# A change to a kernel

A Trainium2 kernel in raw Bass. Each change is traced through the code before it is run; then its result is given, and at the end why.

## The inputs

From the reference program:

~~~python
kernel_name = 'mk_recurrent_d2_jaxref_r8_273d60'
~~~

The reference program's inputs, by name, type and shape:

~~~text
L0_attn_x: float32 [2, 1024, 128]
L0_attn_w_qkv: float32 [128, 3072]
L0_attn_b_qkv: float32 [3072]
L0_attn_w_out: float32 [1024, 128]
L0_attn_b_out: float32 [128]
L0_ffn_router_w: float32 [128, 16]
L0_ffn_router_bias: float32 [16]
L0_ffn_expert_gate_w: float32 [15, 128, 64]
L0_ffn_expert_up_w: float32 [15, 128, 64]
L0_ffn_expert_down_w: float32 [15, 64, 128]
L0_ffn_conv_w: float32 [64, 128, 3]
L0_ffn_shared_up_w: float32 [128, 64]
L0_ffn_shared_down_w: float32 [64, 128]
L1_attn_gamma: float32 [128]
L1_attn_w_qkv: float32 [128, 3072]
L1_attn_w_out: float32 [1024, 128]
L1_ffn_w1_w: float32 [512, 128]
L1_ffn_w1_s: float32 [512]
L1_ffn_w2_w: float32 [512, 128]
L1_ffn_w2_s: float32 [512]
L1_ffn_h1_w: float32 [512, 512]
L1_ffn_h1_s: float32 [512]
L1_ffn_h2_w: float32 [512, 512]
L1_ffn_h2_s: float32 [512]
L1_ffn_w3_w: float32 [128, 512]
L1_ffn_w3_s: float32 [128]
~~~

## The kernel

This version passes the check below. Parts that the changes do not touch are left out, as marked.

~~~python
import math
from contextlib import ExitStack
import concourse.bass as bass
from concourse import mybir
F32 = mybir.dt.float32
F32R = mybir.dt.float32r
ACT = mybir.ActivationFunctionType
ALU = mybir.AluOpType
AX_X = mybir.AxisListType.X
P = 128
SEQS, LEN = 2, 1024
TOKENS = SEQS * LEN
CH = 512
CHUNKS = TOKENS // CH
HALVES = LEN // CH
HEADS, HD = 16, 64
PAIRS = HEADS // 2
STEPS = SEQS * PAIRS
KT = LEN // P
TT = CH // P
# ... lines 21 to 23 left out
HID = 512
HT = HID // P
# ... lines 26 to 34 left out
KB = 1024
W_QK = 2 * P
# ... lines 37 to 40 left out
    def sb(self, name, shape, dt=F32):
        return self.ctx.enter_context(self.nc.sbuf_tensor(self.tag + name, shape, dt))
# ... lines 43 to 51 left out
        self.nc, self.at, self.tag = nc, -(-start // 32) * 32, tag
    def sb(self, name, shape, dt=F32):
        t = self.nc.alloc_sbuf_tensor_at(self.tag + name, shape, dt, offset=self.at)
        self.at += -(-4 * math.prod(shape[1:]) // 32) * 32
        return t
# ... lines 57 to 60 left out
def load_queries(act, a, w, s_bq):
    for s in range(SEQS):
        rows = slice(HD * s, HD * s + HD)
        for odd in range(2):
            of = slice(HD * odd, HD * odd + HD)
# ... lines 66 to 74 left out
def first_norm(nc, c, a, x, xn, eps, weights_t, moe_raw, moe_w, sel_raw, sel, w, room, at, banks,
# ... lines 76 to 100 left out
        at.sem(n) for n in ("s_ident", "s_cols", "s_wq", "s_wo0", "s_mask0", "s_bq", "s_bk", "s_bv", "s_pos", "s_l", "s_raw"))
# ... lines 102 to 105 left out
        at.sem(n) for n in ("s_logits", "s_lg", "s_whi0", "s_parts", "s_route", "s_rex", "s_turn", "s_wt", "s_pad"))
    ORDER = [half + seq * HALVES for half in range(HALVES) for seq in range(SEQS)]
    E = slice(0, EXPERTS)
    SPLIT = (1, 3, 5, 7, 9, 11, 13, 14)
    PARTS = len(SPLIT)
# ... lines 111 to 119 left out
    TILES = (slice(0, 1), slice(1, TT))
    bank = [banks[:, n, :] for n in (6, 7)]
# ... lines 122 to 126 left out
    def sync(sp):
        tokens = a["x"].rearrange("k (s n) -> k s n", s=SEQS)
# ... lines 129 to 195 left out
    def tensor(pe, i):
        if i not in MEAN and i != VAR and i not in SPREAD and i != LOGITS and i not in TURNED:
            return
        if i == 0:
            pe.wait_ge(s_cur, 1)
        elif i == 1:
            bank_free(pe, 0)
        else:
            pe.wait_ge(s_oc, 2 * (i - 2) + 1)
        if i in MEAN:
            tensor_mean(pe, MEAN[i], bank[0])
        elif i == VAR:
            for p in (2, 3):
                tensor_var(pe, p, bank[0][:, p % 2 * TT:p % 2 * TT + TT])
        elif i in SPREAD:
            pe.wait_ge(s_rs, 3)
            tensor_spread(pe, SPREAD[i], bank[0])
        elif i == LOGITS:
            pe.wait_ge(s_l, 32)
            pe.wait_ge(s_cur, CHUNKS)
            for t in range(ALL):
                first = HALO + t % TT * P
                mm = pe.matmul(bank[0][:, t * EXPERTS:(t + 1) * EXPERTS], xn[:, t // TT, first:first + P], rw[:, :],
                               start=True, stop=True)
            mm.then_inc(s_logits, 1)
        else:
            pe.wait_ge(s_route, ROUTE["lo"])
            k = TURNED[i]
            for t in range(TT):
                mm = pe.transpose(bank[0][:, tile(t)], cm[:, k * TT + t, :], c.ident[:, :])
            mm.then_inc(s_turn, 1)
    def bank_free(pe, i):
        if i in MEAN:
            pe.wait_ge(s_cen, MEAN[i] + 1)
        elif i == VAR:
            pe.wait_ge(s_sd, 3)
        elif i in SPREAD:
            pe.wait_ge(s_cur, SPREAD[i] + 1)
        elif i == LOGITS:
            pe.wait_ge(s_lg, 1)
        elif i in TURNED:
            pe.wait_ge(s_wt, TURNED[i] + 1)
# ... lines 238 to 249 left out
    def scalar(act, i):
# ... lines 251 to 259 left out
        elif i in TURNED:
            k = TURNED[i]
            act.wait_ge(s_turn, k + 1)
            act.activation(weights_t[:, k, :], bank[0], ACT.Copy).then_inc(s_wt, 1)
    def vector_centre(dve, p):
        dve.wait_ge(s_mean, p + 1)
        dve.wait_ge(s_cur, 2)
        dve.tensor_tensor(centred[:, p % 2, :], x[:, ORDER[p], :], bank[0], ALU.subtract).then_inc(s_cen, 1)
    def vector_norm(dve, p):
        dve.wait_ge(s_spread, p + 1)
        dve.tensor_tensor(xn[:, ORDER[p], HALO:], centred[:, p % 2, :], bank[0], ALU.mult).then_inc(s_cur, 1)
# ... lines 271 to 278 left out
    def vector_inverse(dve, p):
        dve.wait_ge(s_sd, p + 1)
        dve.reciprocal(inverse[:, :, TILES[p]], norm[:, :, TILES[p]]).then_inc(s_rs, 1)
# ... lines 282 to 285 left out
    def vector_end(dve, i):
# ... lines 287 to 293 left out
        elif i == LOGITS:
            dve.wait_ge(s_logits, 1)
            dve.tensor_tensor(lg[:, :, :], bank[0][:, 0:ALL * EXPERTS].rearrange("r (k t n) -> r k (t n)", k=CHUNKS, n=EXPERTS),
                              rb[:, :, :].rearrange("p t n -> p (t n)").unsqueeze(1).to_broadcast([P, CHUNKS, TT * EXPERTS]),
                              ALU.add).then_inc(s_lg, 1)
    def vector(dve, i):
# ... lines 300 to 304 left out
        elif i == LOGITS + 2:
# ... lines 306 to 311 left out
            dve.tensor_tensor(pr[:, :, E], ex[:, :, :], wide(rsm), ALU.mult).then_inc(s_route, 1)
# ... lines 313 to 325 left out
        elif i == LOGITS + 4:
            dve.reduce_sum(two[:, :], m8[:, :, 0:2], AX_X).then_inc(s_route, 1)
            dve.wait_ge(s_route, ROUTE["two"])
            dve.tensor_scalar(two_eps[:, :], two[:, :], 1e-6, None, ALU.add).then_inc(s_route, 1)
# ... lines 330 to 333 left out
            dve.tensor_tensor(wt[:, :, :], mask[:, :, :], pr[:, :, E], ALU.mult).then_inc(s_route, 1)
        elif i == LOGITS + 5:
            dve.wait_ge(s_route, ROUTE["wt"])
            dve.tensor_tensor(cw[:, :, :], wt[:, :, :], wide(rtwo), ALU.mult).then_inc(s_route, 1)
# ... lines 338 to 343 left out
    def gpsimd_begin(pool):
        pool.memset(c.mean[:, :], 1.0 / P)
        pool.memset(eps[:, :], LN_EPS).then_inc(s_fill, 1)
# ... lines 347 to 370 left out
    s.sync, s.bank_free = sync, bank_free
# ... lines 372 to 377 left out
    s.s_cols, s.s_parts, s.PARTS = s_cols, s_parts, PARTS
    return s
def head_attention(nc, c, xn, w, f, room, at, banks, s_oc):
    s = Const()
    BLK = 128
    BLOCKS = LEN // BLK
    GROUPS, G = 8, 8
    TURN = GROUPS * G
# ... lines 386 to 410 left out
    s_score, s_mul, s_red, s_vt, s_vtc, s_wide, s_o = (
        at.sem(n) for n in ("s_score", "s_mul", "s_red", "s_vt", "s_vtc", "s_wide", "s_o"))
    s_top, s_sub, s_ex, s_sum, s_rec, s_prob, s_pt, s_ptc, s_y, s_yc = (
        at.sem(n) for n in ("s_top", "s_sub", "s_ex", "s_sum", "s_rec", "s_prob", "s_pt", "s_ptc", "s_y", "s_yc"))
# ... lines 415 to 424 left out
    def tensor_project(pe, b, u):
        n = b * UNITS + u
        if u == 0 and b in (0, 1, TT):
            pe.wait_ge(f.s_cur, {0: 1, 1: 2, TT: CHUNKS}[b])
# ... lines 429 to 452 left out
    def tensor_scores(pe, i, half):
# ... lines 454 to 459 left out
        if half == 1 and i >= 1:
            pe.wait_ge(s_mul, 2 * i)
            if i >= 2:
                pe.wait_ge(s_ptc, i - 1)
        for g in range(GROUPS // 2):
            of = i % 2 * GROUPS + half * GROUPS // 2 + g
# ... lines 466 to 469 left out
    def tensor_values(pe, i, half):
        if half == 0:
            if i % 2 == 0:
                pe.wait_ge(s_vo, (i // 2 + 1) * QU)
            pe.wait_ge(s_mul, 2 * i + 1)
# ... lines 475 to 477 left out
    def tensor_turn(pe, n):
        pe.wait_ge(s_prob, n + 1)
        pe.wait_ge(s_mul, 2 * min(n + 2, TURNS))
# ... lines 481 to 517 left out
    def tensor(pe, i):
        tensor_scores(pe, i, 0)
        tensor_scores(pe, i, 1)
        for b, u in units(i, (0, 1)):
            tensor_project(pe, b, u)
        for quarter in range(4):
            if i >= 2:
                tensor_out(pe, i - 2, quarter // 2, quarter % 2)
            for b, u in units(i, (2 + quarter,)):
                tensor_project(pe, b, u)
        tensor_values(pe, i, 0)
        tensor_values(pe, i, 1)
        if i >= 1:
            tensor_turn(pe, i - 1)
        f.tensor(pe, i)
        if i >= 2:
            tensor_y(pe, i - 2)
# ... lines 535 to 555 left out
    def vector_same(dve, i, half):
        dve.wait_ge(s_score, 2 * i + half + 1)
        dve.tensor_tensor(sm[half][:, :, :, :], s_ps[half][:, :, :].rearrange("r s (g h t) -> r (s g) h t", g=GROUPS // 2, t=G),
                          same[:, :, :].unsqueeze(1).to_broadcast([P, SEQS * GROUPS // 2, HEADS, G]), ALU.mult)\
           .then_inc(s_mul, 1)
    def vector_reduce(dve, i, half):
        dve.wait_ge(s_mul, 2 * i + half + 1)
        if i >= 2:
            dve.wait_ge(s_sub, i - 1)
        of = slice(half * GROUPS // 2, half * GROUPS // 2 + GROUPS // 2)
# ... lines 566 to 581 left out
    def vector(dve, i):
        n = i - 1
        vector_same(dve, i, 0)
        vector_same(dve, i, 1)
        for b, u in units(i, (0, 1)):
            vector_project(dve, b, u)
        if 0 <= n:
            dve.wait_ge(s_ex, n + 1)
            dve.reduce_sum(total[n % 2][:, :, :], by_group(ex[n % 2]), AX_X).then_inc(s_sum, 1)
            dve.wait_ge(s_sum, n + 1)
            dve.reciprocal(rtotal[n % 2][:, :, :], total[n % 2][:, :, :]).then_inc(s_rec, 1)
        for b, u in units(i, (2, 3, 4) if i % 2 else ()):
            vector_project(dve, b, u)
        vector_reduce(dve, i, 0)
        for b, u in units(i, (5,) if i % 2 else ()):
            vector_project(dve, b, u)
        vector_reduce(dve, i, 1)
        dve.wait_ge(s_red, 2 * i + 2)
        dve.reduce_max(top[i % 2][:, :, :], by_group(sc[i % 2]), AX_X).then_inc(s_top, 1)
        f.vector(dve, i)
        for b, u in units(i, () if i % 2 else (4, 5)):
            vector_project(dve, b, u)
        f.vector_end(dve, i)
    def vector_last(dve):
        n = TURNS - 1
        dve.wait_ge(s_top, n + 1)
        dve.tensor_tensor(ex[n % 2][:, :, :, :], sc[n % 2][:, :, :, :], over_heads(top[n % 2]), ALU.subtract)\
           .then_inc(s_sub, 1)
        dve.wait_ge(s_ex, n + 1)
        dve.reduce_sum(total[n % 2][:, :, :], by_group(ex[n % 2]), AX_X).then_inc(s_sum, 1)
        dve.wait_ge(s_sum, n + 1)
        dve.reciprocal(rtotal[n % 2][:, :, :], total[n % 2][:, :, :]).then_inc(s_rec, 1)
        dve.wait_ge(s_rec, n + 1)
        dve.wait_ge(s_pt, n - 1)
        dve.tensor_tensor(prob[n % 2][:, :, :, :], ex[n % 2][:, :, :, :], over_heads(rtotal[n % 2]), ALU.mult)\
           .then_inc(s_prob, 1)
# ... lines 618 to 641 left out
    def scalar_exp(act, n):
        act.wait_ge(s_sub, n + 1)
        act.activation(ex[n % 2][:, :, :, :], ex[n % 2][:, :, :, :], ACT.Exp, scale=SCALE).then_inc(s_ex, 1)
# ... lines 645 to 649 left out
    def scalar_y(act, n):
        act.wait_ge(s_y, n + 1)
        tokens = c.y[:, :].rearrange("r (s b o g t) -> r s b o g t", s=SEQS, t=G, g=GROUPS, o=BLK // TURN)
# ... lines 653 to 675 left out
    def gpsimd_keys(pool, b, j):
# ... lines 677 to 681 left out
        pool.tensor_tensor(kb[:, heads, :], w.pos[:, b * BLK:b * BLK + BLK].unsqueeze(1).to_broadcast([P, UNIT, BLK]),
                           w.bk[:, heads].unsqueeze(2).to_broadcast([P, UNIT, BLK]), ALU.add).then_inc(s_kb, 1)
# ... lines 684 to 718 left out
    s.vector_begin, s.vector, s.vector_last = vector_begin, vector, vector_last
# ... lines 720 to 725 left out
def experts(nc, c, f, head, x, xn, xr, xr_hi, xr_lo, eps, weights_t, moe_w, sel, at, only, keep):
    s = Const()
    banks = at.banks(*((n, [P, CH]) for n in ("g_ps0", "u_ps0", "g_ps1", "u_ps1", "w_ps0", "w_ps1", "y_ps", "n_ps")))
    g_ps, u_ps, w_ps = ([banks[i][:, :] for i in of] for of in ((0, 2), (1, 3), (4, 5)))
    y_ps, n_ps = (t[:, :] for t in banks[6:])
    x_hi, x_lo = ([only.sb(f"xm_{part}{i}", [P, HALO + CH], F32R) for i in range(2)] for part in ("hi", "lo"))
    sg, su = ([only.sb(f"{n}{i}", [P, CH]) for i in range(2)] for n in ("sg", "su"))
# ... lines 733 to 739 stand in the diff
    s_g, s_u, s_w, s_sg, s_su, s_h, s_hhi, s_hlo, s_y = (
        at.sem(n) for n in ("s_g", "s_u", "s_w", "s_sg", "s_su", "s_h", "s_hhi", "s_hlo", "s_y"))
    s_xhi, s_xlo, s_w8, s_own, s_sum, s_gate, s_gated, s_new = (
        at.sem(n) for n in ("s_xhi", "s_xlo", "s_w8", "s_own", "s_sum", "s_gate", "s_gated", "s_new"))
    s_mean, s_cen, s_sq, s_var, s_sd, s_rs, s_spread, s_xn = (
        at.sem(n) for n in ("s_mean", "s_cen", "s_sq", "s_var", "s_sd", "s_rs", "s_spread", "s_xn"))
    s_rsq, s_rvar, s_rsd, s_rclip, s_rrs, s_rspread, s_xr, s_xrhi, s_xrlo = (
        at.sem(n) for n in ("s_rsq", "s_rvar", "s_rsd", "s_rclip", "s_rrs", "s_rspread", "s_xr", "s_xrhi", "s_xrlo"))
    s_gcol = at.sem("s_gcol")
    ALL = CHUNKS * EPAIRS
    LAST = CHUNKS - 1
    NORMS = ("sum", "gate", "gated", "new", "mean", "cen", "sq", "var", "sd", "rs", "spread", "xn",
             "rsq", "rvar", "rsd", "rclip", "rrs", "rspread", "xr", "xr_hi", "xr_lo")
    NORMS_AT = ((), (0, 3), (3, 4), (4, 7), (7, 10), (10, 13), (13, 17), (17, 21))
    def norms(n):
        if n < EPAIRS or n >= ALL:
            return 0, ()
        return n // EPAIRS - 1, NORMS[slice(*NORMS_AT[n % EPAIRS])] if n % EPAIRS else ()
    def gates(kn):
        return (n_ps, n_ps) if kn < LAST else (gate[:, :], new[:, :])
# ... lines 760 to 792 left out
    def scalar_norm(act, kn, name):
        if name == "gate":
# ... lines 795 to 799 left out
            act.activation(gates(kn)[0], res[:, :], ACT.Silu).then_inc(s_gate, 1)
# ... lines 801 to 803 left out
        elif name == "sd":
            act.wait_ge(s_var, kn + 1)
            act.activation(norm[:, :], n_ps[:, 0:TT], ACT.Sqrt, bias=eps[:, :]).then_inc(s_sd, 1)
# ... lines 807 to 815 left out
    def vector_norm(dve, kn, name):
        if name == "sum":
            dve.wait_ge(s_y, (kn + 1) * EPAIRS)
            dve.wait_ge(s_own, kn + 1)
            dve.tensor_tensor(res[:, :], own[:, :], y_ps, ALU.add).then_inc(s_sum, 1)
        elif name == "gated":
            dve.wait_ge(s_gate, kn + 1)
            dve.scalar_tensor_tensor(out=gates(kn)[1], in0=c.y[:, kn * CH:kn * CH + CH], scalar=c.cols[:, 0:1],
                                     in1=gates(kn)[0], op0=ALU.add, op1=ALU.mult).then_inc(s_gated, 1)
        elif name == "new":
            dve.wait_ge(s_gated, kn + 1)
            dve.tensor_tensor(x[:, kn, :], x[:, kn, :], gates(kn)[1], ALU.add).then_inc(s_new, 1)
# ... lines 828 to 833 left out
        elif name == "xn":
            dve.wait_ge(s_spread, kn + 1)
            dve.tensor_tensor(xn[:, kn, now], centred[:, :], n_ps, ALU.mult).then_inc(s_xn, 1)
# ... lines 837 to 842 left out
        elif name == "xr":
            dve.wait_ge(s_gcol, 1)
            dve.wait_ge(s_rspread, kn + 1)
            dve.scalar_tensor_tensor(out=xr[:, kn, :], in0=xn[:, kn, now], scalar=gcol[:, :], in1=n_ps,
                                     op0=ALU.mult, op1=ALU.mult).then_inc(s_xr, 1)
# ... lines 848 to 851 left out
    def tensor_gates(pe, n):
        def product(to, w, e, k, cut, first, last):
            hi, lo = hi_lo(w, e)
            pe.matmul(to, hi, x_hi[k % 2][:, cut], start=first, stop=False)
            pe.matmul(to, lo, x_hi[k % 2][:, cut], start=False, stop=False)
            return pe.matmul(to, hi, x_lo[k % 2][:, cut], start=False, stop=last)
# ... lines 858 to 860 left out
        if n == 0:
            pe.wait_ge(f.s_parts, f.PARTS)
# ... lines 863 to 866 left out
        mm = product(g_ps[n % 2], "wg", e, k, now, True, e < EPAIRS - 1)
# ... lines 868 to 873 left out
        product(u_ps[n % 2], "wu", e, k, now, True, True).then_inc(s_u, 1)
# ... lines 875 to 883 left out
    def tensor(pe, n):
        k, e = n // EPAIRS, n % EPAIRS
        after_y = e == 0 and k
        if n < ALL:
            tensor_gates(pe, n)
            if not after_y:
                tensor_weights(pe, n)
        t = n - 2
        if 0 <= t < ALL:
            k_y, e_y = t // EPAIRS, t % EPAIRS
            if t == 0:
                pe.wait_ge(head.s_oc, 2 * head.TURNS - 1)
            if e_y == 0 and k_y:
                pe.wait_ge(s_sum, k_y)
            pe.wait_ge(s_hlo, t + 1)
            hi, lo = hi_lo("wd", e_y)
            r = t % RING
            pe.matmul(y_ps, hi, h_hi[r][:, :], start=e_y == 0, stop=False)
            pe.matmul(y_ps, lo, h_hi[r][:, :], start=False, stop=False)
            pe.matmul(y_ps, hi, h_lo[r][:, :], start=False, stop=e_y == EPAIRS - 1).then_inc(s_y, 1)
        if n < ALL and after_y:
            tensor_weights(pe, n)
        kn, names = norms(n)
        for name in names:
            tensor_norm(pe, kn, name)
        if n < ALL and e == EPAIRS - 1:
            pe.wait_ge(s_h, n)
            pe.matmul(w_ps[0], sel[:, EPAIRS * P:], weights_t[:, k, :], start=True, stop=True).then_inc(s_w8, 1)
    def scalar_x(act):
        act.activation(x_hi[0][:, :], xn[:, 0, :], ACT.Copy).then_inc(s_xhi, 1)
    def scalar(act, n):
        k, e = n // EPAIRS, n % EPAIRS
        if n < ALL:
# ... lines 917 to 919 left out
            act.activation(sg[n % 2][:, :], g_ps[n % 2], ACT.Silu).then_inc(s_sg, 1)
# ... lines 921 to 934 left out
    def vector_x(dve):
        dve.wait_ge(s_xhi, 1)
        dve.tensor_tensor(x_lo[0][:, :], xn[:, 0, :], x_hi[0][:, :].bitcast(F32), ALU.subtract).then_inc(s_xlo, 1)
    def vector(dve, n):
        k, e = n // EPAIRS, n % EPAIRS
        if n == 0:
            dve.wait_ge(f.s_cols, 16)
            dve.tensor_scalar(gcol[:, :], c.cols[:, 1:2], 1.0, float(P) ** 0.5, ALU.add, ALU.mult).then_inc(s_gcol, 1)
        dve.wait_ge(s_u, n + 1)
        dve.wait_ge(s_sg, n + 1)
        dve.tensor_tensor(su[n % 2][:, :], sg[n % 2][:, :], u_ps[n % 2], ALU.mult).then_inc(s_su, 1)
        if n >= RING:
            dve.wait_ge(s_hlo, n - RING + 1)
        dve.wait_ge(s_w, n + 1)
        dve.wait_ge(s_su, n + 1)
        dve.tensor_tensor(h[n % RING][:, :], su[n % 2][:, :], w_ps[n % 2], ALU.mult).then_inc(s_h, 1)
        if e == EPAIRS - 1:
            if k:
                dve.wait_ge(s_sum, k)
            dve.wait_ge(s_w8, k + 1)
            dve.tensor_tensor(own[:, :], xn[:, k, now], w_ps[0], ALU.mult).then_inc(s_own, 1)
        kn, names = norms(n)
        for name in names:
            vector_norm(dve, kn, name)
    def gpsimd(pool, n):
# ... lines 960 to 967 left out
        if e == 2 and k + 1 < CHUNKS:
            pool.wait_ge(s_xhi, k + 2)
            pool.tensor_tensor(x_lo[(k + 1) % 2][:, :], xn[:, k + 1, :], x_hi[(k + 1) % 2][:, :].bitcast(F32),
                               ALU.subtract).then_inc(s_xlo, 1)
    s.ALL = ALL
# ... lines 973 to 979 stand in the diff
def second_attention(nc, c, head, e, a, xr, xr_hi, xr_lo, early, pairs, late, at):
    s = Const()
    w_raw = early.sb("w_raw", [P, PAIRS, W_V])
# ... lines 983 to 988 left out
    w_hi, w_lo = (pairs.sb(n, [P, PAIRS, W_QK], F32R) for n in ("w_hi", "w_lo"))
# ... lines 990 to 1005 left out
        at.sem(n) for n in ("s_fill", "s_rowfill", "s_w1", "s_wo", "s_whi1", "s_wlo"))
# ... lines 1007 to 1009 left out
    s_v, s_den, s_osum, s_rcp, s_on, s_out = (
        at.sem(n) for n in ("s_v", "s_den", "s_osum", "s_rcp", "s_on", "s_out"))
    s_qhi, s_lo, s_khi, s_kall, s_d = (at.sem(n) for n in ("s_qhi", "s_lo", "s_khi", "s_kall", "s_d"))
# ... lines 1013 to 1093 left out
    def bank_free(pe, turn):
        if turn == 0:
            pe.wait_ge(e.s_xr, LAST)
            return
        unit_out(pe, *pj_uses[turn - 1])
    def unit_out(pe, q, u):
        if u[0] == "max":
            pe.wait_ge(s_mxr, all_out[q, u[1]])
        elif u[0] == "qk":
            _, t, half = u
            pe.wait_ge(s_d if t else s_lo, 2 * q + half + 1)
# ... lines 1105 to 1110 left out
        elif u[0] == "out":
            pe.wait_ge(s_out, 2 * q + u[1] + 1)
        elif u[1] == "var":
            pe.wait_ge(e.s_sd, CHUNKS)
        elif u[1] == "spread":
            pe.wait_ge(e.s_xn, CHUNKS)
        elif u[1] == "rvar":
            pe.wait_ge(e.s_rsd, CHUNKS)
        else:
            pe.wait_ge(e.s_xr, CHUNKS)
# ... lines 1121 to 1174 left out
    def tensor_maxima(pe, q, n):
# ... lines 1176 to 1180 left out
        if q == 0 and n < 3:
            if n == 0:
                pe.wait_ge(e.s_h, e.ALL)
                pe.wait_ge(e.s_own, CHUNKS)
            elif n == 2:
                pe.wait_ge(s_lo, 1)
# ... lines 1187 to 1228 left out
    def tensor_outputs(pe, m, slot):
# ... lines 1230 to 1232 left out
        if j == 0:
            if m or half:
                pe.wait_ge(s_osum, 2 * m + half)
            else:
                pe.wait_ge(e.s_cen, CHUNKS)
# ... lines 1238 to 1260 left out
    def tensor(pe, m, b):
        first, second = maximum(m, b, 0), maximum(m, b, 1)
        begin = (m, b) == (0, 0)
        if first and not begin:
            tensor_maxima(pe, *first)
        if m < STEPS:
            if begin:
                pe.wait_ge(s_fill, 2)
            tensor_scores(pe, m, 2 * b)
            tensor_scores(pe, m, 2 * b + 1)
        if begin:
            tensor_maxima(pe, *first)
        elif second:
            tensor_maxima(pe, *second)
        if before(m, b):
            tensor_unit(pe, *before(m, b))
        if begin:
            tensor_maxima(pe, *second)
        last = 16 * m + 2 * b - 2
        if 0 <= last < 16 * STEPS:
            tensor_outputs(pe, last // 16, last % 16)
            tensor_outputs(pe, last // 16, last % 16 + 1)
        if after(m, b):
            tensor_unit(pe, *after(m, b))
        for q, u in norm_at(m, b):
            if u[1] != "mean":
                bank_free(pe, turn_of[q, u])
            e.tensor_norm(pe, LAST, u[1])
    def scalar_split(act, p):
        act.wait_ge(s_w, 16 * PAIRS)
        act.activation(w_hi[:, p, :], w_raw[:, p, 0:W_QK], ACT.Copy).then_inc(s_whi, 1)
# ... lines 1292 to 1345 left out
    def scalar(act, m, b):
        if m < STEPS:
            for slot in (2 * b, 2 * b + 1):
# ... lines 1349 to 1354 left out
                act.activation(prob[:, n % RING, :, :], st_ps[:, slot % 2, :, :], ACT.Exp, scale=SCALE).then_inc(s_exp, 1)
# ... lines 1356 to 1378 left out
    def vector_split(dve, p):
        dve.wait_ge(s_whi, p + 1)
        dve.tensor_tensor(w_lo[:, p, :], w_raw[:, p, 0:W_QK], w_hi[:, p, :].bitcast(F32), ALU.subtract).then_inc(s_wlo, 1)
    def vector_low(dve, q, u):
        _, t, half = u
        whole = unit_bank(q, u)
        if t == 0:
            dve.wait_ge(s_qhi, 2 * q + half + 1)
            dve.tensor_tensor(q_lo[q % 2][:, half_of(half)], whole, q_hi[q % 2][:, half_of(half)].bitcast(F32),
                              ALU.subtract).then_inc(s_lo, 1)
# ... lines 1389 to 1395 left out
    def vector_spread_max(dve, q, u):
        half = u[1]
        dve.wait_ge(s_pj, count_of[q, u])
        dve.tensor_tensor(q_max[:, half_of(half)].rearrange("p (i n) -> p i n", i=TT),
                          unit_bank(q, u)[:, 0:P].unsqueeze(1).to_broadcast([P, TT, P]),
                          diag[:, half_of(half)].rearrange("p (i n) -> p i n", i=TT), ALU.mult).then_inc(s_max, 1)
    def vector_add_out(dve, q, u):
        half = u[1]
        if q % PAIRS:
            dve.wait_ge(s_out, 2 * (q - 1) + half + 1)
        dve.wait_ge(s_pj, count_of[q, u])
        y = c.y[:, q // PAIRS * LEN + half * CH:q // PAIRS * LEN + half * CH + CH]
        if q % PAIRS:
            dve.tensor_tensor(y, pj_ps[:, :], y, ALU.add).then_inc(s_out, 1)
        else:
            dve.tensor_copy(y, pj_ps[:, :]).then_inc(s_out, 1)
# ... lines 1412 to 1434 left out
    def vector_normalize(dve, q, half):
# ... lines 1436 to 1439 left out
        dve.tensor_tensor(o_n[:, half, :], o_sum[:, half, :], rden[:, half, :], ALU.mult).then_inc(s_on, 1)
# ... lines 1441 to 1458 left out
    def vector(dve, m, b):
        first, second = maximum(m, b, 0), maximum(m, b, 1)
        if first:
            vector_maxima(dve, *first)
        was = (m, b - 1) if b else (m - 1, BATCHES - 1)
        if after(*was) and AFTER[was[1]][0] == "out":
            vector_add_out(dve, *after(*was))
        vector_invert(dve, m, b)
        for name in NORMS_AT.get((m, b), ()):
            e.vector_norm(dve, LAST, name)
        at_b = before(m, b)
        if second:
            vector_maxima(dve, *second)
        if at_b and at_b[1][0] == "tr":
            vector_spread_max(dve, *at_b)
        if at_b and at_b[1][0] == "qk":
            vector_low(dve, *at_b)
        if b == 1 and m >= 1:
            vector_normalize(dve, m - 1, 0)
        if b == 5 and m >= 1:
            vector_normalize(dve, m - 1, 1)
# ... lines 1480 to 1487 left out
    def gpsimd(pool, m, slot):
# ... lines 1489 to 1502 left out
        pool.tensor_tensor(total, old, new, ALU.add).then_inc(s_acc, 1)
# ... lines 1504 to 1507 left out
    s.scalar_split, s.vector_split = scalar_split, vector_split
    s.s_pj, s.s_st, s.s_exp, s.s_mxr, s.s_pv, s.s_acc = s_pj, s_st, s_exp, s_mxr, s_pv, s_acc
    s.s_osum, s.s_out = s_osum, s_out
# ... lines 1511 to 1513 left out
def last_network(nc, c, e, t2, a, x, xn, out, raw, at, token_places, weight_place, pair_place, raw_place, late_place):
    s = Const()
    w_hi = {"h1": [token_places[i // 2][0].sb(f"h1_hi{i}", [P, HID], F32R) for i in range(HT)],
            "h2": [token_places[i // 2][1].sb(f"h2_hi{i}", [P, HID], F32R) for i in range(HT)],
            "m1": [token_places[2][0].sb("m1_hi0", [P, HID], F32R)], "m2": [token_places[2][0].sb("m2_hi0", [P, HID], F32R)],
            "m3": [token_places[2][1].sb(f"m3_hi{i}", [P, P], F32R) for i in range(HT)]}
    w_lo = {n: weight_place.sb(n + "_lo", list(t.shape), F32R) for n, t in raw.items()}
# ... lines 1521 to 1523 left out
    act_hi, act_lo = ([[place.sb(f"act{i}{m}{part}", [P, CH], F32R) for m in range(HT)]
                       for i, place in enumerate((first, late_place, late_place))]
# ... lines 1526 to 1531 stand in the diff
    s_full = [at.sem(f"s_full{i}") for i in range(BANKS)]
    s_sg, s_t, s_a, s_hi, s_hi_a, s_lo = (at.sem(n) for n in ("s_sgm", "s_t", "s_a", "s_him", "s_hi_a", "s_lom"))
    s_xhi, s_xlo, s_last, s_gate, s_mul, s_fin, s_store = (
        at.sem(n) for n in ("s_xhim", "s_xlom", "s_last", "s_gatem", "s_mul", "s_fin", "s_store"))
    tiles = [(n, t) for n in ("m1", "m2", "h1", "h2", "m3") for t in range(raw[n].shape[1])]
    cut_by = {n: max(i for i, (of, _) in enumerate(tiles) if of == n) + 1 for n in raw}
    EARLY = cut_by["h1"]
    USES = 2 * HT + 2 * HT
    WHOLES = 3 * HT
    def use(k, layer, m, second=0):
        n = k * USES + (2 * m + second if layer == 0 else 2 * HT + (layer - 1) * HT + m)
        return n % BANKS, n // BANKS
# ... lines 1544 to 1548 left out
    def whole_no(k, layer, m):
        return k * WHOLES + layer * HT + m
    def col(n, m):
        return c.cols[:, 2 + n * HT + m:3 + n * HT + m]
    def sync_raw(sp):
        sp.wait_ge(e.s_xrlo, CHUNKS)
        for n, t in raw.items():
# ... lines 1556 to 1564 stand in the diff
        return pe.matmul(to[:, :], w_hi[n][t][:, cut], lo[:, :], start=False, stop=last)
    def bank_free(pe, b, n):
        if n == 0:
            if b < 4:
                pe.wait_ge(t2.s_exp, 16 * STEPS)
            elif b < 6:
                pe.wait_ge(t2.s_mxr, t2.MXR_END)
            else:
                pe.wait_ge(t2.s_osum, 2 * STEPS)
            return
        k, layer, m, second = used((n - 1) * BANKS + b)
        if layer:
            pe.wait_ge(s_a, k * 2 * HT + (layer - 1) * HT + m + 1)
        elif second:
            pe.wait_ge(s_t, k * HT + m + 1)
# ... lines 1580 to 1589 stand in the diff
        for second, w in ((0, "m1"), (1, "m2")):
            b, n = use(k, 0, m, second)
            if k == 0 and m == 0:
                split(pe, w)
            bank_free(pe, b, n)
            product(pe, bank[b], w, 0, tile(m), x_hi, x_lo, True, True).then_inc(s_full[b], 1)
    def tensor_hidden(pe, k, layer, m):
        w = ("h1", "h2")[layer - 1]
        b, n = use(k, layer, m)
        bank_free(pe, b, n)
        for j in range(HT):
            if k == 0 and m == 0 and j == 0:
                split(pe, w)
            if m == 0:
# ... lines 1604 to 1620 stand in the diff
            act.wait_ge(s_raw, 16 * len(raw))
            act.wait_ge(t2.s_pj, t2.V_HALF)
        if i == EARLY:
            act.wait_ge(t2.s_pj, t2.V_END)
        act.activation(w_hi[n][t][:, :], raw[n][:, t, :], ACT.Copy).then_inc(s_hi_w, 1)
    def gpsimd_split(pool, i):
        n, t = tiles[i]
        pool.wait_ge(s_hi_w, i + 1)
        pool.tensor_tensor(w_lo[n][:, t, :], raw[n][:, t, :], w_hi[n][t][:, :].bitcast(F32), ALU.subtract).then_inc(s_lo_w, 1)
    def vector_split(dve, i):
# ... lines 1631 to 1636 stand in the diff
            act.wait_ge(s_full[b], n + 1)
        act.wait_ge(s_t, k * HT + m + 1)
        act.activation(act_hi[0][m][:, :], whole[whole_no(k, 0, m) % RING][:, :], ACT.Copy).then_inc(s_hi, 1)
    def scalar_first(act, k, m):
        b, n = use(k, 0, m)
# ... lines 1642 to 1644 left out
        act.activation(sg[m % 2][:, :], bank[b][:, :], ACT.Silu, scale=col(0, m)).then_inc(s_sg, 1)
# ... lines 1646 to 1649 left out
    def scalar_hidden(act, k, layer, m):
        b, n = use(k, layer, m)
        w_no = whole_no(k, layer, m)
        act.wait_ge(s_lo, w_no - RING + 1)
# ... lines 1654 to 1663 stand in the diff
            dve.wait_ge(t2.s_st, 16 * (STEPS - 1))
        else:
            b, n = use(k - 1, 0, HT - 1, 1)
            dve.wait_ge(s_full[b], n + 1)
        dve.tensor_copy(x_hi[:, :], xn[:, k, HALO:]).then_inc(s_xhi, 1)
        dve.wait_ge(s_xhi, k + 1)
        dve.tensor_tensor(x_lo[:, :], xn[:, k, HALO:], x_hi[:, :].bitcast(F32), ALU.subtract).then_inc(s_xlo, 1)
    def vector_cut(dve, k, m):
        dve.wait_ge(s_hi, k * HT + m + 1)
        dve.tensor_tensor(act_lo[0][m][:, :], whole[whole_no(k, 0, m) % RING][:, :], act_hi[0][m][:, :].bitcast(F32),
                          ALU.subtract).then_inc(s_lo, 1)
    def vector_first(dve, k, m):
        b, n = use(k, 0, m, 1)
        w_no = whole_no(k, 0, m)
        if w_no >= RING:
            dve.wait_ge(s_lo, w_no - RING + 1)
# ... lines 1680 to 1683 left out
        dve.scalar_tensor_tensor(out=whole[w_no % RING][:, :], in0=bank[b][:, :], scalar=col(1, m), in1=sg[m % 2][:, :],
                                 op0=ALU.mult, op1=ALU.mult).then_inc(s_t, 1)
# ... lines 1686 to 1689 left out
    def vector_hidden(dve, k, layer, m):
        w_no = whole_no(k, layer, m)
        if m == 0 and layer == 1:
            if k:
                b, n = use(k - 1, 2, HT - 1)
# ... lines 1695 to 1698 left out
        if k and m == 0 and layer == 2:
            dve.wait_ge(s_last, k)
        dve.wait_ge(s_a, k * 2 * HT + (layer - 1) * HT + m + 1)
        hi = act_hi[layer][m]
        dve.tensor_copy(hi[:, :], whole[w_no % RING][:, :]).then_inc(s_hi_a, 1)
        dve.wait_ge(s_hi_a, k * 2 * HT + (layer - 1) * HT + m + 1)
# ... lines 1705 to 1723 stand in the diff
    with ExitStack() as ctx:
        at = Place(nc, ctx)
        c = Const()
        c.ident = at.sb("ident", [P, P])
        c.ones = at.sb("ones", [P, P])
        c.mean = at.sb("mean", [P, P])
        c.y = at.sb("y", [P, TOKENS])
        c.cols = at.sb("cols", [P, 2 + 4 * HT + 1 + 1])
# ... lines 1732 to 1737 stand in the diff
        room = Region(nc, XR)
        w = Const()
        w.wq, w.wkv = room.sb("head_wq", [P, HEADS, HD]), room.sb("head_wkv", [P, HEADS, P])
        FIRST = nc.sbuf_base
        room = Region(nc, FIRST)
        weights_t = room.sb("weights_t", [CW, CHUNKS, CH], F32R)
# ... lines 1744 to 1751 left out
        HEAD = room.at
# ... lines 1753 to 1755 left out
        first = first_norm(nc, c, a, x, xn, eps, weights_t, moe_raw, moe_w, sel_raw, sel, w, room, at,
# ... lines 1757 to 1759 left out
        only = Region(nc, HEAD)
        keep = Region(nc, HEAD + 41 * KB)
# ... lines 1762 to 1765 left out
        t2 = second_attention(nc, c, head, e, a, xr, xr_hi, xr_lo, early, pairs, late, at)
        behind = Region(nc, late.at)
        raw = {n: behind.sb(f"{n}_w", [P, of, size]) for n, (of, size) in MLP_W.items()}
        WEIGHTS = late.at
        token_places = [[Region(nc, XR + 8 * KB * i + 4 * KB * half) for half in range(2)] for i in range(3)]
        end = last_network(nc, c, e, t2, a, x, xn, out, raw, at, token_places, Region(nc, WEIGHTS), Region(nc, HEAD + 56 * KB),
# ... lines 1772 to 1774 left out
        SPLIT = 8
        END = STEPS - 1
        SPLIT_END = 4
        def splits_at(m, b):
            if m == END:
                return [end.EARLY + 2 * b, end.EARLY + 2 * b + 1] if b < SPLIT_END else []
            return [m - PAIRS] if b == 4 and 0 <= m - PAIRS < end.EARLY else []
        with nc.Block() as block:
# ... lines 1783 to 1789 left out
            def _(pe):
# ... lines 1791 to 1808 left out
                for m in range(STEPS):
                    for b in range(BATCHES):
                        t2.tensor(pe, m, b)
# ... lines 1812 to 1819 stand in the diff
                end.tensor_hidden(pe, 0, 1, 3)
                end.tensor_hidden(pe, 0, 2, 0)
# ... lines 1822 to 1830 stand in the diff
                                end.tensor_hidden(pe, k, layer, m)
                end.tensor_last(pe, CHUNKS - 1)
            @block.scalar
            def _(act):
# ... lines 1835 to 1854 left out
                t2.scalar_begin(act)
                for m in range(STEPS):
                    for b in range(BATCHES):
# ... lines 1858 to 1877 stand in the diff
                first.vector_begin(dve)
                head.vector_begin(dve)
                for i in range(TURNS - 1):
                    head.vector(dve, i)
                e.vector_x(dve)
                head.vector(dve, TURNS - 1)
                head.vector_last(dve)
                for n in range(e.ALL):
# ... lines 1886 to 1888 left out
                    if SPLIT <= n < SPLIT + PAIRS:
                        t2.vector_split(dve, n - SPLIT)
                t2.vector_begin(dve)
# ... lines 1892 to 1906 stand in the diff
                t2.vector(dve, STEPS, 3)
                end.vector_hidden(dve, 0, 1, 1)
                t2.vector(dve, STEPS, 4)
                end.vector_hidden(dve, 0, 1, 2)
                t2.vector(dve, STEPS, 5)
                end.vector_hidden(dve, 0, 1, 3)
                end.vector_hidden(dve, 0, 2, 0)
# ... lines 1914 to 1922 stand in the diff
                        for m in range(HT):
                            if (k, layer) != (0, 1) and (k, layer, m) != (0, 2, 0):
                                end.vector_hidden(dve, k, layer, m)
                end.vector_last(dve, CHUNKS - 1)
            @block.gpsimd
            def _(pool):
# ... lines 1929 to 1940 left out
                for m in range(STEPS):
                    for slot in range(16):
                        t2.gpsimd(pool, m, slot)
# ... lines 1944 to 1949 stand in the diff
    from concourse.bass_utils import run_bass_kernel_spmd
    i = {k: np.asarray(v) for k, v in inputs.items()}
    f = np.float32
# ... lines 1953 to 2003 left out
    tokens = np.arange(P) // HEADS
# ... lines 2005 to 2015 left out
~~~

## The check

Each version is built for the chip and then run in the instruction-level simulator with its race detector on. The run must end, and the outputs must be finite and agree with the reference within bounds. A version can fail by a data race, a semaphore race, a deadlock, NaN or inf, wrong values, a read of memory that it has not written, or a refusal by the build. The simulator fills memory that was never written with NaN and refuses most reads of bytes that still belong to an earlier tile. The race detector takes semaphore waits and drains, with what follows from them, as order. Queue order serves between TensorE's matmuls and transposes, except in the row-tile case below; on another engine it does not order a compute instruction's write after an earlier compute instruction's read, whatever the distance. It also counts as data races, when nothing orders them, two engines on one PSUM bank and 32-partition quadrant, reads included; two matmuls from different row tiles of one tiling mode into one bank and quadrant; and two Pool instructions in which different Q7 cores both read or both write the same 16 partitions, the cores being counted from each operand's start partition. A wait on an engine's compute instruction covers its earlier compute instructions. Most reads of SBUF or PSUM bytes last written under another tensor's name are refused, padding included.

## Change 1, to the kernel above

~~~diff
--- before.py
+++ after.py
@@ -733,7 +733,7 @@
     RING = 4
     h = [only.sb(f"h{i}", [P, CH]) for i in range(RING)]
     h_hi, h_lo = ([only.sb(f"h{i}{part}", [P, CH], F32R) for i in range(RING)] for part in ("hi", "lo"))
-    gcol, idle = keep.sb("gcol", [P, 1]), keep.sb("idle", [P, 1])
+    gcol, idle = keep.sb("gcol", [P, 1]), c.idle
     own, gate, res, new = (keep.sb(n, [P, CH]) for n in ("own", "gate", "res", "new"))
     centred, squares, rsquares = (keep.sb(n, [P, CH]) for n in ("n1cen", "n1sq", "r1sq"))
     norm, inverse, rnorm, rclip, rinverse = (keep.sb(n, [P, TT]) for n in ("n1norm", "n1inv", "r1norm", "r1clip", "r1inv"))
@@ -973,7 +973,7 @@
     s.tensor, s.scalar, s.vector, s.gpsimd = tensor, scalar, vector, gpsimd
     s.tensor_gates, s.tensor_weights, s.scalar_x, s.vector_x = tensor_gates, tensor_weights, scalar_x, vector_x
     s.tensor_norm, s.scalar_norm, s.vector_norm = tensor_norm, scalar_norm, vector_norm
-    s.scalar_root_table = scalar_root_table
+    s.scalar_root_table, s.eps = scalar_root_table, eps
     s.s_y, s.s_sum, s.s_own, s.s_h, s.s_sg, s.s_su = s_y, s_sum, s_own, s_h, s_sg, s_su
     s.s_cen, s.s_sd, s.s_xn, s.s_rsd, s.s_xr, s.s_xrlo = s_cen, s_sd, s_xn, s_rsd, s_xr, s_xrlo
     return s
@@ -1526,6 +1526,7 @@
                       for part, first in (("hi", pair_place), ("lo", raw_place)))
     sg = [raw_place.sb(f"sgm{i}", [P, CH]) for i in range(2)]
     gate, res, fin = (late_place.sb(n, [P, CH]) for n in ("gate_m", "res_m", "fin"))
+    idle = c.idle
     BANKS = 7
     bank = at.banks(*((f"bank{i}", [P, CH]) for i in range(BANKS + 1)))
     s_raw, s_hi_w, s_lo_w, s_lo_v = at.sem("s_raw2"), at.sem("s_hi_w"), at.sem("s_lo_w"), at.sem("s_lo_v")
@@ -1556,9 +1557,10 @@
             sp.dma_start(t[:, :, :], a[n].rearrange("k (t n) -> k t n", t=t.shape[1])).then_inc(s_raw, 16)
     def sync_out(sp):
         for k in range(CHUNKS):
-            sp.wait_ge(s_fin, k + 1)
-            sp.dma_start(out[:, k * CH:k * CH + CH], fin[:, :]).then_inc(s_store, 16)
-        sp.wait_ge(s_store, 16 * CHUNKS)
+            for i, of in enumerate(PARTS[k]):
+                sp.wait_ge(s_fin, part_no[k, i])
+                sp.dma_start(out[:, k * CH + of.start:k * CH + of.stop], fin[:, of]).then_inc(s_store, 16)
+        sp.wait_ge(s_store, 16 * part_no[CHUNKS - 1, 1])
     def product(pe, to, n, t, cut, hi, lo, first, last):
         pe.matmul(to[:, :], w_hi[n][t][:, cut], hi[:, :], start=first, stop=False)
         pe.matmul(to[:, :], w_lo[n][:, t, cut], hi[:, :], start=False, stop=False)
@@ -1580,10 +1582,10 @@
         else:
             pe.wait_ge(s_sg, k * HT + m + 1)
     def split(pe, w):
-        if cut_by[w] <= EARLY:
-            pe.wait_ge(s_lo_w, cut_by[w])
+        if w == "h2":
+            pe.wait_ge(s_lo_v, HT)
         else:
-            pe.wait_ge(s_lo_v, cut_by[w] - EARLY)
+            pe.wait_ge(s_lo_w, cut_by[w] - (HT if w == "m3" else 0))
     def tensor_first(pe, k, m):
         if m == 0:
             pe.wait_ge(s_xlo, k + 1)
@@ -1604,17 +1606,25 @@
                 pe.wait_ge(s_lo, whole_no(k, layer - 1, j) + 1)
             mm = product(pe, bank[b], w, j, tile(m), act_hi[layer - 1][j], act_lo[layer - 1][j], j == 0, j == HT - 1)
         mm.then_inc(s_full[b], 1)
+    PARTS = [[slice(0, CH)]] * (CHUNKS - 1) + [[slice(0, CH // 2), slice(CH // 2, CH)]]
+    part_no = {(k, i): sum(len(p) for p in PARTS[:k]) + i + 1 for k in range(CHUNKS) for i in range(len(PARTS[k]))}
+    def last_bank(i):
+        return bank[BANKS] if i == 0 else bank[use(CHUNKS, 0, 0)[0]]
     def tensor_last(pe, k):
-        for j in range(HT):
-            if j == 0:
-                if k == 0:
-                    split(pe, "m3")
-                    pe.wait_ge(t2.s_out, 2 * STEPS)
-                else:
-                    pe.wait_ge(s_gate, k)
-            pe.wait_ge(s_lo, whole_no(k, 2, j) + 1)
-            mm = product(pe, bank[BANKS], "m3", j, slice(0, P), act_hi[2][j], act_lo[2][j], j == 0, j == HT - 1)
-        mm.then_inc(s_last, 1)
+        if k == 0:
+            split(pe, "m3")
+            pe.wait_ge(t2.s_out, 2 * STEPS)
+        else:
+            pe.wait_ge(s_gate, part_no[k - 1, 0])
+        for i, of in enumerate(PARTS[k]):
+            if i:
+                bank_free(pe, *use(CHUNKS, 0, 0))
+            for j in range(HT):
+                pe.wait_ge(s_lo, whole_no(k, 2, j) + 1)
+                pe.matmul(last_bank(i)[:, of], w_hi["m3"][j][:, :], act_hi[2][j][:, of], start=j == 0, stop=False)
+                pe.matmul(last_bank(i)[:, of], w_lo["m3"][:, j, :], act_hi[2][j][:, of], start=False, stop=False)
+                mm = pe.matmul(last_bank(i)[:, of], w_hi["m3"][j][:, :], act_lo[2][j][:, of], start=False, stop=j == HT - 1)
+            mm.then_inc(s_last, 1)
     def scalar_split(act, i):
         n, t = tiles[i]
         if i == 0:
@@ -1631,6 +1641,8 @@
         n, t = tiles[i]
         dve.wait_ge(s_hi_w, i + 1)
         dve.tensor_tensor(w_lo[n][:, t, :], raw[n][:, t, :], w_hi[n][t][:, :].bitcast(F32), ALU.subtract).then_inc(s_lo_v, 1)
+    def scalar_table(act, function):
+        act.activation(idle[:, :], e.eps[:, :], function)
     def scalar_cut(act, k, m):
         if k and m == 0:
             b, n = use(k - 1, 1, HT - 1)
@@ -1654,10 +1666,11 @@
         act.wait_ge(s_full[b], n + 1)
         act.activation(whole[w_no % RING][:, :], bank[b][:, :], ACT.Gelu, scale=col(1 + layer, m)).then_inc(s_a, 1)
     def scalar_last(act, k):
-        if k:
-            act.wait_ge(s_mul, k)
-        act.wait_ge(s_last, k + 1)
-        act.activation(gate[:, :], bank[BANKS][:, :], ACT.Silu, scale=col(4, 0)).then_inc(s_gate, 1)
+        for i, of in enumerate(PARTS[k]):
+            if k:
+                act.wait_ge(s_mul, part_no[k - 1, 0])
+            act.wait_ge(s_last, part_no[k, i])
+            act.activation(gate[:, of], last_bank(i)[:, of], ACT.Silu, scale=col(4, 0)).then_inc(s_gate, 1)
     def vector_x(dve, k):
         if k == 0:
             dve.wait_ge(t2.s_pj, t2.V_END)
@@ -1705,19 +1718,20 @@
         dve.tensor_tensor(act_lo[layer][m][:, :], whole[w_no % RING][:, :], hi[:, :].bitcast(F32), ALU.subtract)\
            .then_inc(s_lo, 1)
     def vector_last(dve, k):
-        if k:
-            dve.wait_ge(s_fin, k)
-        dve.wait_ge(s_gate, k + 1)
-        dve.tensor_tensor(res[:, :], c.y[:, k * CH:k * CH + CH], gate[:, :], ALU.mult).then_inc(s_mul, 1)
-        if k:
-            dve.wait_ge(s_store, 16 * k)
-        dve.wait_ge(s_mul, k + 1)
-        dve.tensor_tensor(fin[:, :], x[:, k, :], res[:, :], ALU.add).then_inc(s_fin, 1)
+        for i, of in enumerate(PARTS[k]):
+            tokens = slice(k * CH + of.start, k * CH + of.stop)
+            dve.wait_ge(s_gate, part_no[k, i])
+            dve.tensor_tensor(res[:, of], c.y[:, tokens], gate[:, of], ALU.mult).then_inc(s_mul, 1)
+            if k:
+                dve.wait_ge(s_store, 16 * k)
+            dve.wait_ge(s_mul, part_no[k, i])
+            dve.tensor_tensor(fin[:, of], x[:, k, of], res[:, of], ALU.add).then_inc(s_fin, 1)
     s.TILES, s.EARLY = len(tiles), EARLY
     s.sync_raw, s.sync_out = sync_raw, sync_out
     s.tensor_first, s.tensor_hidden, s.tensor_last = tensor_first, tensor_hidden, tensor_last
     s.vector_split, s.gpsimd_split, s.scalar_split, s.scalar_first, s.scalar_hidden, s.scalar_last = (
         vector_split, gpsimd_split, scalar_split, scalar_first, scalar_hidden, scalar_last)
+    s.scalar_table = scalar_table
     s.vector_x, s.vector_first, s.vector_hidden, s.vector_last = vector_x, vector_first, vector_hidden, vector_last
     return s
 def two_layers(nc, a, out):
@@ -1732,6 +1746,7 @@
         x = at.sb("x", [P, CHUNKS, CH])
         xn = at.sb("xn", [P, CHUNKS, HALO + CH])
         eps = at.sb("eps", [P, 1])
+        c.idle = at.sb("idle", [P, 1])
         XR = nc.sbuf_base
         xr = at.sb("xr", [P, CHUNKS, CH])
         xr_hi, xr_lo = (at.sb(n, [P, CHUNKS, CH], F32R) for n in ("xr_hi", "xr_lo"))
@@ -1812,8 +1827,8 @@
                 t2.tensor(pe, STEPS, 0)
                 for m in range(HT):
                     end.tensor_first(pe, 0, m)
+                t2.tensor(pe, STEPS, 1)
                 end.tensor_hidden(pe, 0, 1, 0)
-                t2.tensor(pe, STEPS, 1)
                 end.tensor_hidden(pe, 0, 1, 1)
                 t2.tensor(pe, STEPS, 3)
                 end.tensor_hidden(pe, 0, 1, 2)
@@ -1822,9 +1837,9 @@
                 t2.tensor(pe, STEPS, 7)
                 for k in range(CHUNKS):
                     if k:
-                        end.tensor_last(pe, k - 1)
                         for m in range(HT):
                             end.tensor_first(pe, k, m)
+                        end.tensor_last(pe, k - 1)
                     for layer in (1, 2):
                         for m in range(HT):
                             if (k, layer) != (0, 1) and (k, layer, m) != (0, 2, 0):
@@ -1858,20 +1873,22 @@
                         t2.scalar(act, m, b)
                         for i in splits_at(m, b):
                             end.scalar_split(act, i)
+                end.scalar_table(act, ACT.Silu)
                 t2.scalar(act, STEPS, 0)
                 for m in range(HT):
                     end.scalar_first(act, 0, m)
-                end.scalar_hidden(act, 0, 1, 0)
+                end.scalar_table(act, ACT.Gelu)
                 t2.scalar(act, STEPS, 1)
                 for k in range(CHUNKS):
                     if k:
-                        end.scalar_last(act, k - 1)
                         for m in range(HT):
                             end.scalar_first(act, k, m)
+                        end.scalar_last(act, k - 1)
+                        end.scalar_table(act, ACT.Gelu)
                     for layer in (1, 2):
                         for m in range(HT):
-                            if (k, layer, m) != (0, 1, 0):
-                                end.scalar_hidden(act, k, layer, m)
+                            end.scalar_hidden(act, k, layer, m)
+                    end.scalar_table(act, ACT.Silu)
                 end.scalar_last(act, CHUNKS - 1)
             @block.vector
             def _(dve):
@@ -1892,15 +1909,14 @@
                 for m in range(STEPS):
                     for b in range(BATCHES):
                         t2.vector(dve, m, b)
-                        if m == END:
-                            for i in splits_at(m, b):
-                                end.vector_split(dve, i)
-                            if b == SPLIT_END:
-                                end.vector_x(dve, 0)
+                        if m == END and b == SPLIT_END:
+                            end.vector_x(dve, 0)
+                        if m == END and b >= SPLIT_END:
+                            end.vector_split(dve, end.EARLY + b - SPLIT_END)
                 t2.vector(dve, STEPS, 0)
-                t2.vector(dve, STEPS, 1)
                 for m in range(HT):
                     end.vector_first(dve, 0, m)
+                t2.vector(dve, STEPS, 1)
                 end.vector_x(dve, 1)
                 end.vector_hidden(dve, 0, 1, 0)
                 t2.vector(dve, STEPS, 2)
@@ -1914,9 +1930,9 @@
                 t2.vector(dve, STEPS + 1, 0)
                 for k in range(CHUNKS):
                     if k:
-                        end.vector_last(dve, k - 1)
                         for m in range(HT):
                             end.vector_first(dve, k, m)
+                        end.vector_last(dve, k - 1)
                     if k and k + 1 < CHUNKS:
                         end.vector_x(dve, k + 1)
                     for layer in (1, 2):
@@ -1944,6 +1960,8 @@
                         if m < END and slot % 2:
                             for i in splits_at(m, slot // 2):
                                 end.gpsimd_split(pool, i)
+                for i in range(end.TILES - HT, end.TILES):
+                    end.gpsimd_split(pool, i)
 def kernel(**inputs):
     import numpy as np
     import concourse.bacc as bacc
~~~

### Trace

1. Hunks, in order.
- 733: `idle` leaves `keep` and becomes `c.idle`; later `keep` tiles move 32 bytes down.
- 973: exports `eps`.
- 1526: `idle = c.idle` in `last_network`.
- 1556: `sync_out` stores by parts (`s_fin`, `s_store`).
- 1580: `split` waits on `s_lo_v` for h2 and on `s_lo_w` otherwise.
- 1604: `PARTS`, `part_no`, `last_bank`; the last chunk goes in two halves, into `bank[7]` and one ring bank.
- 1631: `scalar_table` writes `idle` from `eps` with no wait and no increment.
- 1654: `scalar_last` by parts.
- 1705: `vector_last` by parts; `wait_ge(s_fin, k)` is removed.
- 1732: `c.idle` allocated before `XR`; all later addresses shift together.
- 1812, 1822: TensorE order changes.
- 1858: ScalarE gets table calls, and `scalar_last` moves after `scalar_first`.
- 1892, 1914: VectorE splits only h2; `vector_last` moves after `vector_first`.
- 1944: Pool splits the m3 tiles.

2. Numbers. CHUNKS = 4, HT = 4, USES = 16, WHOLES = 12. Tiles: m1 0, m2 1, h1 2–5, h2 6–9, m3 10–13. EARLY = 6, TILES = 14. part_no: (0,0)=1, (1,0)=2, (2,0)=3, (3,0)=4, (3,1)=5. The final wait is `s_store` ≥ 80, and five DMAs give 80.

3. Weight splits. ScalarE at m = END cuts tiles 6–13 for b = 0..3, so `s_hi_w` reaches 14. VectorE splits `EARLY + b - 4` for b = 4..7 (BATCHES = 8, from `slot // 2` over 16 slots), which is tiles 6–9, so `s_lo_v` = 4 = HT. Pool splits 0–5 at m = 8..13 and then 10–13, so `s_lo_w` ends at 10. `split("m3")` waits for 14 − 4 = 10. The counts match, and Pool's operands are SBUF only.

4. Is `w_lo["m3"]` written by Pool over bytes still in use? `weight_place` starts at `WEIGHTS = late.at`, taken after `raw` was allocated from `behind`; the code after `last_network(...` that shows any aliasing is left out. Pool waits on `s_hi_w` ≥ 11..14, the same waits VectorE made before. These follow ScalarE's `wait_ge(t2.s_pj, t2.V_END)`. Pool also runs after its own t2 loop. The printed lines show no overlapping reader.

5. Second bank. `use(4,0,0)`: n = 64, bank 1, trip 9. `bank_free(pe,1,9)` resolves `used(57)`, which is k = 3, offset 9, so layer 1, m = 1. It waits for `s_a` ≥ 24 + 1 + 1 = 26, the last reader of bank 1. Half 0 sits in `bank[7]` and half 1 in bank 1, so ScalarE's read of half 0 and TensorE's writes of half 1 use different banks. Each half opens with `start=True`. `bank[7]` reuse is closed by `wait_ge(s_gate, part_no[k-1,0])`.

6. Removed `wait_ge(s_fin, k)`. The write of `res` for chunk k follows the VectorE read of `res` in the `fin` add of chunk k−1, and queue order does not serve for that. Between them VectorE runs `vector_hidden` calls, each with `dve.wait_ge(s_hi_a, ...)` on its own later `tensor_copy`. A wait on an engine's compute instruction covers its earlier compute instructions, so the read is ordered. For k = 3, `vector_last(2)` is followed by eight hidden calls. The two halves of chunk 3 touch disjoint columns of `res`, `fin` and `gate`. `fin` reuse is closed by `wait_ge(s_store, 16*k)`.

7. Is the wait `s_store` ≥ 48 for part (3,1) ambiguous, with store 4 in flight? VectorE already passed 48 in part (3,0), before the add that raises `s_fin` to 4 and releases store 4. The threshold is therefore met only by stores 1–3. Stores 4 and 5 share the semaphore, and only the full 80 is awaited.

8. `act_hi[2]` reuse is guarded by `wait_ge(s_last, k)`; for k ≤ 3 the count k is still chunk k−1's single part. `gate` reuse is closed by `s_mul` ≥ part_no[k−1,0].

9. Deadlock, chunk boundary k = 1. TensorE runs `tensor_first(1,m)`, needing `s_xlo` ≥ 2, given early by `vector_x(1)`. Its banks 2,3,4,5,6,0,1,2 were last used by uses 9–16, freed through `s_a` and `s_sg`. `vector_first(1,0)` waits for `s_lo` ≥ 12 − RING + 1, from VectorE's own earlier calls. All three engines order first, then last, so no cycle forms. `vector_x(k+1)` waits on `s_full` of `tensor_first(k,3)`, which is issued earlier.

10. Deadlock around `STEPS, 1`. All three engines now run first(0,·), then t2(STEPS,1), then hidden(0,1,0), a consistent order. Does `tensor_hidden(0,1,0)` need a cut that stands behind t2 work? It does, harmlessly, since that t2 work precedes it on TensorE too. Does `bank_free` with n = 0, b = 6 block? `tensor_first(0,3)` uses n = 6, bank 6, trip 0, and waits for `t2.s_osum` ≥ 2·STEPS. The last outputs are issued in `t2.tensor(pe, STEPS, 0)` (last = 254, slots 14 and 15). `vector_first(0,3)` now precedes `t2.vector(STEPS,1)` and needs bank 0, trip 1, which TensorE fills after that wait. If the final `s_osum` increment were in `t2.vector(STEPS,1)`, this would be a cycle. The printed `vector` at b = 1 calls `vector_invert` and `vector_normalize`. The `o_sum` producer is left out; `t2.scalar(STEPS,0)` precedes `scalar_first`, and in the passing order `scalar_first(0,·)` also preceded `t2.scalar(STEPS,1)`. No printed line closes a cycle.

11. `scalar_table`. It reads `eps`, written by Pool's memset and awaited long before through the norms; the operand is legal, [128,1] fp32 in SBUF. Each call writes `idle[:, :]` with no `.then_inc`. Are successive writes ordered? The Trainium skill, PSUM page, states that ScalarE's queue is strict FIFO, but that concerns issue. A wait on a later ScalarE compute instruction covers its earlier compute instructions, directly or through another engine.
- First call against the earlier `scalar_root_table` write: many waits through TensorE and VectorE lie between.
- Silu to Gelu at k = 0: `scalar_cut` waits on `s_t`, which follows `s_sg` of an activation issued after the Silu call.
- Gelu to Silu: `scalar_hidden` layer 2 waits on `s_full`, which follows `s_lo`, then `s_a` of a later Gelu.
- Silu to Gelu at k ≥ 1: again `s_t` after `s_sg`.
Every pair is closed. With one name `c.idle` in its own allocation, no aliasing arises, and nothing reads it.

12. Address shift. `XR`, `FIRST` and `HEAD` all move by the same amount, and offsets are relative. `keep` shrinks by 32 bytes, which moves its tiles relative to neighbours; `gcol` stays in place and the last tile ends lower. The total cannot be formed from the printed lines.

13. Weighing. No fault is certain on the printed lines. The riskiest new access is the `res` write without `s_fin`, closed by `dve.wait_ge(s_hi_a, ...)` in `vector_hidden`. Next comes the reordering around `t2.s_osum`, whose producer is left out, and then the Pool write of `w_lo["m3"]`. The forecast is a pass.

Verdict before the run: it passes the check (chance of passing: 66 in 100).

### Result

The version passed the check.

## Why change 1 passed

A near version failed with a data race:

~~~text
PsumBankConflict: PSUM bank conflict (core 0): Activation READ(bank7) and the earlier PE WRITE(bank7) both use PSUM bank 7, partitions 0-31, and nothing orders them: the earlier instruction is PE instruction #6192 and engine Activation is only synchronized with PE instructions through #6180.
Prior Instruction I-8549 :  PE Matmult out=[dt.float32@bank7_set+256:[[512, 128], [1, 256]]] in=[dt.float32r@act23lo_234_set+256:[[512, 128], [1, 256]], dt.float32r@m3_hi3_200_set:[[128, 128], [1, 128]]] start_tensor_calc=False stop_tensor_calc=True tile_size=(128, 128) tile_position=(0, 0)  update:S[s_last]++1
[cut]
~~~

From that version to this one:

~~~diff
--- before.py
+++ after.py
@@ -1609,4 +1609,6 @@
     PARTS = [[slice(0, CH)]] * (CHUNKS - 1) + [[slice(0, CH // 2), slice(CH // 2, CH)]]
     part_no = {(k, i): sum(len(p) for p in PARTS[:k]) + i + 1 for k in range(CHUNKS) for i in range(len(PARTS[k]))}
+    def last_bank(i):
+        return bank[BANKS] if i == 0 else bank[use(CHUNKS, 0, 0)[0]]
     def tensor_last(pe, k):
         if k == 0:
@@ -1615,10 +1617,12 @@
         else:
             pe.wait_ge(s_gate, part_no[k - 1, 0])
-        for of in PARTS[k]:
+        for i, of in enumerate(PARTS[k]):
+            if i:
+                bank_free(pe, *use(CHUNKS, 0, 0))
             for j in range(HT):
                 pe.wait_ge(s_lo, whole_no(k, 2, j) + 1)
-                pe.matmul(bank[BANKS][:, of], w_hi["m3"][j][:, :], act_hi[2][j][:, of], start=j == 0, stop=False)
-                pe.matmul(bank[BANKS][:, of], w_lo["m3"][:, j, :], act_hi[2][j][:, of], start=False, stop=False)
-                mm = pe.matmul(bank[BANKS][:, of], w_hi["m3"][j][:, :], act_lo[2][j][:, of], start=False, stop=j == HT - 1)
+                pe.matmul(last_bank(i)[:, of], w_hi["m3"][j][:, :], act_hi[2][j][:, of], start=j == 0, stop=False)
+                pe.matmul(last_bank(i)[:, of], w_lo["m3"][:, j, :], act_hi[2][j][:, of], start=False, stop=False)
+                mm = pe.matmul(last_bank(i)[:, of], w_hi["m3"][j][:, :], act_lo[2][j][:, of], start=False, stop=j == HT - 1)
             mm.then_inc(s_last, 1)
     def scalar_split(act, i):
@@ -1667,5 +1671,5 @@
                 act.wait_ge(s_mul, part_no[k - 1, 0])
             act.wait_ge(s_last, part_no[k, i])
-            act.activation(gate[:, of], bank[BANKS][:, of], ACT.Silu, scale=col(4, 0)).then_inc(s_gate, 1)
+            act.activation(gate[:, of], last_bank(i)[:, of], ACT.Silu, scale=col(4, 0)).then_inc(s_gate, 1)
     def vector_x(dve, k):
         if k == 0:
~~~

The easiest place to break was the last chunk, which `PARTS` splits into columns 0 to 255 and 256 to 511. ScalarE's Silu on the first half waits only for `s_mul` ≥ 3 and `s_last` ≥ 4, and TensorE then goes straight on to the second half.

In the near version both halves used `bank[BANKS]`. The message names that pair. An Activation READ(bank7) meets I-8549, PE instruction #6192, which writes `bank7_set+256`, while ScalarE is synchronized only through #6180. The gap of 12 equals the second half's 4 × 3 matmuls.

The rule comes from the message: two engines on one bank and quadrant need an order. The Trainium skill, page PSUM — Partial Sum Buffer, agrees that disjoint columns of a bank still collide, with an error and wrong reads on trn2. Whole-bank chunks are protected by `pe.wait_ge(s_gate, part_no[k - 1, 0])`, which orders nothing between two halves.

`last_bank(i)` moves the second half to `use(CHUNKS, 0, 0)`, where n = 64 gives bank 1, trip 9. `bank_free(pe, *use(CHUNKS, 0, 0))` holds those matmuls until use 57, chunk 3, layer 1, m = 1, is read: `s_a` ≥ 26. ScalarE's read of bank 1 waits for `s_last` ≥ 5. This version on a chip: not run.

The trace in hindsight. Step 5 decided it: the halves sit in `bank[7]` and bank 1, and the near version's conflict shows what that prevents.

Step 9 holds. Uses 16 to 23 wait on uses 9 to 16: `s_a` frees 9 to 15, and `s_sg` frees use 16 for bank 2, trip 3. Step 4 is false in saying that the aliasing is left out and that no overlapping reader is printed. `behind = Region(nc, late.at)` and `WEIGHTS = late.at` start at the same address, and `w_lo` takes the shapes of `raw` in the same order, so `w_lo["m3"]` lies over `raw["m3"]`. ScalarE's copy of `raw[n][:, t, :]` reads those bytes, and `pool.wait_ge(s_hi_w, i + 1)` orders Pool's write after it.

Steps 10 and 12 rested on left-out lines, step 3 inferred BATCHES = 8, and step 5 inferred `used`. The pass settles, for the simulator, the `t2.s_osum` cycle, Pool's write of `w_lo["m3"]` and the space.

To carry over. When a matmul output is split by columns so that one part is read while TensorE writes the next, check that the parts lie in different PSUM banks, and that a borrowed bank has a wait on its last reader.
